# A change to a kernel

A Trainium2 kernel in raw Bass for eight cores. Each change is traced through the code before it is run; then its result is given, and at the end why.

## The inputs

The reference program's inputs, by name, type and shape, before any split over the cores:

~~~text
x: float32 [32, 128, 160]
ctx_2048: float32 [32, 128, 256]
L0_xattn_a1_wq: float32 [160, 1280]
L0_xattn_a1_wk: float32 [160, 1280]
L0_xattn_a1_wv: float32 [160, 1280]
L0_xattn_a1_wo: float32 [1280, 160]
L0_xattn_a1_bo: float32 [160]
L0_xattn_a2_wq: float32 [160, 1280]
L0_xattn_a2_wk: float32 [256, 1280]
L0_xattn_a2_wv: float32 [256, 1280]
L0_xattn_a2_wo: float32 [1280, 160]
L0_xattn_a2_bo: float32 [160]
L0_xattn_ff_w1: float32 [160, 1280]
L0_xattn_ff_b1: float32 [1280]
L0_xattn_ff_w2: float32 [640, 160]
L0_xattn_ff_b2: float32 [160]
L0_xattn_ln1_g: float32 [160]
L0_xattn_ln1_b: float32 [160]
L0_xattn_ln2_g: float32 [160]
L0_xattn_ln2_b: float32 [160]
L0_xattn_ln3_g: float32 [160]
L0_xattn_ln3_b: float32 [160]
L1_xattn_Wq: float32 [160, 160]
L1_xattn_Wk: float32 [160, 256]
L1_xattn_Wv: float32 [160, 256]
L1_xattn_Wk_ip: float32 [160, 256]
L1_xattn_Wv_ip: float32 [160, 256]
L1_xattn_Wo: float32 [160, 160]
L1_xattn_bo: float32 [160]
~~~

## The kernel

This version passes the check below. Parts that the changes do not touch are left out, as marked.

~~~python
from contextlib import ExitStack
import concourse.bass as bass
from concourse import mybir
F32 = mybir.dt.float32
F32R = mybir.dt.float32r
ACT = mybir.ActivationFunctionType
ALU = mybir.AluOpType
AX = mybir.AxisListType
CORES = 8
P = 128
B, N, C = 32 // CORES, 128, 160
T = B * N
CR = C - P
CTX = 256
KC = CTX // P
HEADS, DH = 20, 64
INNER = HEADS * DH
PAIRS = HEADS // 2
FF = 4 * C
FT = FF // P
EPS = 1e-5
SCALE = float(DH) ** -0.5
VCH = 512
VCHUNKS = -(-INNER // VCH)
H1, D1 = 20, 8
TEXT = 77
IP = N - TEXT
SCALE1 = float(D1) ** -0.5
QH = 32 // D1
Q1 = H1 // QH
W1 = B * Q1
SEGS = [(0, TEXT), (TEXT, N)]
GROUP_W = 2
OGROUPS = -(-Q1 // GROUP_W)
LAG_T, LAG_O = 3, 4
STEPS = PAIRS + LAG_O
UNITS = 2 * PAIRS
CTX_AT = 3
K_AHEAD = 2
V_LATE = {(0, 1): (0, 0), (0, 2): (0, 1), (0, 4): (1, 0), (0, 5): (1, 1), (0, 7): (2, 0), (0, 8): (2, 1), (1, 8): (2, 0), (1, 9): (2, 1)}
FILL_AT = STEPS - 2
KV_AT = {PAIRS + 2: 0, PAIRS + 3: 1}
WARM_UP = 30
LAG1_T, LAG1_V = 2, 4
QGROUP = VCH // P
GROUPS = W1 // QGROUP
KBD_SLOTS = 8
QUERY_AT = {4: 2, 6: 3}
K_STACKS = 2
HALF = INNER // 2
SLOTS = 8
# ... lines 52 to 61 left out
CHUNKS = weight_chunks()
EARLY = 12
LAYER_1 = 18
CONST_AT = 26
DVE_EARLY = 2
DVE_LOWS = range(14, 16)
POOL_FIRST = 14
CHUNKS_A_STEP = 2
T_BY_DVE = {(0, 1, 0)} | {(1, p, 0) for p in range(PAIRS)}
POOL_SKIPS = ((0, 0), (0, 6))
SPLIT_LATER = (2, 8)
HT = T // 2
KEYS_AT = {(0, FT - 2): (2,), (0, FT - 1): (3,), (1, 0): (4,)}
PARTS = [(0, 0, B), (1, 0, B), (2, 0, B // 2), (2, B // 2, B)]
def bank_tiles(projection, own):
    tiles = [(projection, 0, 0)]
    for a in range(2):
        for s in range(STEPS):
            if s < PAIRS and (a, s) != (0, 0) and (projection == "q" or a == 0 or s >= K_AHEAD):
                tiles.append((projection, a, s))
            if projection == "k" and a == 0 and PAIRS <= s < PAIRS + K_AHEAD:
                tiles.append(("k", 1, s - PAIRS))
            if (a, s) in V_LATE:
                tiles.append(("v", a, *V_LATE[a, s]))
        if a == 0:
            tiles += [("v", 1, c, j) for c in range(2) for j in range(2)]
    tiles += [("kv", b) for b in range(0 if projection == "q" else 1, B, 2)]
    tiles += [(own, h, t) for h in range(2) for t in range(FT)]
    return tiles
def places(tiles):
    return {t: i for i, t in enumerate(tiles)}
A_AT, B_AT = places(bank_tiles("q", "gate")), places(bank_tiles("k", "value"))
def v_slot(a, c):
    return (a + c) % 2
def build(nc, x_d, ctx_d, weights_d, rests_d, wo1, wo2, w2, b1_cols, rows, l1_kv, l1_wq, l1_wo, ident_d, mask_d, spread_d, out_d):
    es = ExitStack()
    with es:
        def sb(name, shape, dt=F32):
            return es.enter_context(nc.sbuf_tensor(name, shape, dt))
        def sem(name):
            return es.enter_context(nc.semaphore(name))
# ... lines 103 to 109 left out
        staging = sb("staging", [P, SLOTS * HALF])
# ... lines 111 to 114 left out
        row = sb("row", [P, 10, C])
        b1c = sb("b1c", [P, 2 * FT])
        ident = sb("ident", [P, P])
        mask = sb("mask", [P, QH + 2 + Q1 * 32])
        spread = sb("spread", [P, OGROUPS, P])
        minus_half, eps_t = sb("minus_half", [P, B]), sb("eps_t", [P, B])
        warm = sb("warm", [P, 2])
        zero = warm[:, 0:1]
        head_mask, seg_mask, sum_cols = mask[:, 0:QH], mask[:, QH:QH + 2], mask[:, QH + 2:QH + 2 + Q1 * 32]
        xc = sb("xc", [P, B, C])
        xb = sb("xb", [P, B, C])
        n_hi = sb("n_hi", [P, T], F32R)
# ... lines 127 to 131 left out
        V = sb("V", [P, 2, B, VCH])
        prob = sb("prob", [P, 2, 2, T])
        pT = sb("pT", [P, 2, T])
# ... lines 135 to 141 left out
        vz = sb("vz", [P, B * CTX + CTX])
        ctx_raw = vz[:, 0:B * CTX].rearrange("p (b d) -> p b d", b=B)
        EXT = C + 2 * CR
        n_ext = prob[:, :, :, :].rearrange("p a h n -> p (a h n)")[:, 0:B * EXT].rearrange("p (b c) -> p b c", b=B)
        v_flat = V[:, :, :, :].rearrange("p a b n -> p (a b n)")
# ... lines 147 to 153 left out
        UNIT = Q1 * P
        kv_raw = [t[:, :, :].rearrange("p k n -> p (k n)")[:, UNIT:UNIT + 2 * C] for t in (qT, kT)]
# ... lines 156 to 162 left out
        c_text, c_ip = (staging[:, i * KC * T:(i + 1) * KC * T].rearrange("p (k b n) -> p k b n", k=KC, b=B) for i in range(2))
        kT1 = staging[:, 2 * KC * T:2 * KC * T + W1 * N]
        wo3_at = 2 * KC * T + W1 * N
        wo3 = staging[:, wo3_at:wo3_at + OGROUPS * C].rearrange("p (k n) -> p k n", n=C)
        vx = [vz[:, i * H1 * 32:(i + 1) * H1 * 32] for i in range(2)]
        kbd = [split[name][i][:, k * T:(k + 1) * T] for name in ("k1", "v1") for i in range(2) for k in range(2)]
        qT1 = c_all[:, :, :, :].rearrange("p s k n -> p (s k) n")
        prob1 = prob[:, :, :, :].rearrange("p a h (q n) -> p (a h) q n", q=QH)
        wq_main = strB[:, 0:C]
        assert 2 * T + UNIT <= 2 * KC * T
        xT = staging[:, 0:T]
        xTr = staging[0:CR, T:2 * T]
        oT1 = v_flat[:, 0:2 * OGROUPS * N].rearrange("p (b k n) -> p b k n", b=2, k=OGROUPS)
        rden1 = v_flat[:, 2 * OGROUPS * N:2 * OGROUPS * N + N]
        o_raw = v_flat[:, 2 * OGROUPS * N + N:2 * OGROUPS * N + N + OGROUPS * N]
        pA, pB, pS0, pS1, pT_, pO, pY0, pY1 = (es.enter_context(nc.psum_tensor(n, [P, 512], F32)) for n in
                                               ("pA", "pB", "pS0", "pS1", "pT_", "pO", "pY0", "pY1"))
        pS = [pS0, pS1]
# ... lines 181 to 184 left out
        pT1 = [pT_, pY0]
        qT_at = [pY0 if j < 2 else pB for j in range(GROUPS)]
        y1 = pA[:, 0:C]
        o1 = [bank[:, 0:OGROUPS * N] for bank in (pO, pY1)]
        sums1 = [bank[:, OGROUPS * N:OGROUPS * N + N] for bank in (pO, pY1)]
        r1 = pA[:, 0:OGROUPS * N]
        r1_last = [bank[:, 0:N] for bank in (pB, pT_, pY0)]
        def yout(b):
            return pY[b // 2][:, (b % 2) * C:(b % 2) * C + C]
        ident_in, ln1_in, rows_in, const_in, ctx_in, wA_in, wB_in, kv1_in, stored = (
# ... lines 195 to 210 left out
            sem(n) for n in ("xT_full", "xT_done", "khi_done", "k_split", "kT_full", "kT1_done", "kbd_done", "v1_done"))
        q_full, qhi_done, q_split, qT_full, qT1_done = (
            sem(n) for n in ("q_full", "qhi_done", "q_split", "qT_full", "qT1_done"))
        s1_full, mx1_done, sub1_done, e1_done, t1_full, t1_done, av1_full, r1_done, r1_full, o_copied, o1_done, vx_zero = (
            sem(n) for n in ("s1_full", "mx1_done", "sub1_done", "e1_done", "t1_full", "t1_done", "av1_full", "r1_done",
                             "r1_full", "o_copied", "o1_done", "vx_zero"))
        y1_full, x3_done, wo3_in = sem("y1_full"), sem("x3_done"), sem("wo3_in")
        block = es.enter_context(nc.Block())
        def slot(i):
            name, part, c0, c1 = CHUNKS[i]
            k = i % SLOTS
            return staging[0:3 * CR if part == "rest" else P, k * HALF:k * HALF + c1 - c0]
# ... lines 223 to 235 left out
        def _(sp_eng):
            def load(i):
                name, part, c0, c1 = CHUNKS[i]
                if i >= SLOTS:
                    sp_eng.wait_ge(lo_done[i % SLOTS], i // SLOTS)
                if part == "rest":
                    source = rests_d[name][:, c0:c1]
                else:
                    k0 = 0 if part == "main" else part * P
                    source = weights_d[name][k0:k0 + P, c0:c1]
                sp_eng.dma_start(slot(i), source).then_inc(stage_in[i % SLOTS], 16)
            for i in range(2):
                sp_eng.dma_start(xc[:, 2 * i:2 * i + 2, :],
                                 x_d[2 * i:2 * i + 2].rearrange("b p c -> p b c")).then_inc(x_in[i], 16)
            sp_eng.wait_ge(x_in[0], 16)
            for i in range(EARLY):
                load(i)
            sp_eng.dma_start(ctx_raw, ctx_d.rearrange("b p d -> p b d")).then_inc(ctx_in, 16)
            for i in range(EARLY, LAYER_1):
                load(i)
            sp_eng.dma_start(wo[0][:, :, :], wo1.rearrange("(t p) n -> p t n", p=P)).then_inc(wA_in, 16)
            sp_eng.dma_start(row[:, 2:10, :], rows[2:10].unsqueeze(0).broadcast_to([P, 8, C])).then_inc(rows_in, 16)
            for i in range(LAYER_1, len(CHUNKS)):
                load(i)
                if i == CONST_AT:
                    sp_eng.dma_start(mask[:, :], mask_d).then_inc(const_in, 16)
                    sp_eng.dma_start(spread[:, :, :], spread_d).then_inc(const_in, 16)
                    sp_eng.dma_start(b1c[:, :], b1_cols).then_inc(const_in, 16)
                    sp_eng.dma_start(kv_w1[:, :], l1_kv[1]).then_inc(kv1_in, 16)
                if CHUNKS[i][0] == "k2" and i + 1 < len(CHUNKS) and CHUNKS[i + 1][0] == "v2":
                    sp_eng.dma_start(wo[1][:, :, :], wo2.rearrange("(t p) n -> p t n", p=P)).then_inc(wB_in, 16)
            sp_eng.wait_ge(y_full, 1)
            sp_eng.dma_start(wo[0][:, 0:FT, :], w2.rearrange("(t p) n -> p t n", p=P)).then_inc(wA_in, 16)
            sp_eng.dma_start(kv_w0, l1_kv[0]).then_inc(wA_in, 16)
            for k in range(SLOTS):
                sp_eng.wait_ge(lo_done[k], len(range(k, len(CHUNKS), SLOTS)))
            sp_eng.dma_start(wo3, l1_wo.rearrange("k p n -> p k n")).then_inc(wo3_in, 16)
            sp_eng.wait_ge(y_full, 2)
            sp_eng.dma_start(wq_main, l1_wq[0:P]).then_inc(wB_in, 16)
            sp_eng.dma_start(rest1[:, :], l1_wq[P:C]).then_inc(wB_in, 16)
            for b in range(B):
                sp_eng.wait_ge(x3_done, b + 1)
                sp_eng.dma_start(out_d[b], xc[:, b, :]).then_inc(stored, 16)
            sp_eng.wait_ge(stored, 16 * B)
        @block.gpsimd
        def _(pool):
# ... lines 282 to 285 left out
            def low(i):
                pool.wait_ge(hi_done[i % SLOTS], i // SLOTS + 1)
                rest = CHUNKS[i][1] == "rest"
                if rest:
                    pool.wait_ge(lo_done[(i - 1) % SLOTS], (i - 1) // SLOTS + 1)
                lo, values, hi = lo_operands(i)
                pool.tensor_tensor(lo, values, hi, ALU.subtract).then_inc(lo_done[i % SLOTS], 1)
                if rest:
                    pool.wait_ge(lo_done[i % SLOTS], i // SLOTS + 1)
            def root(k):
                n, b0, b1 = PARTS[k]
                pool.wait_ge(mv_ready, B * n + b1)
                pool.tensor_tensor(rstd[:, 0, b0:b1], mv[:, b0:b1, 1], eps_t[:, b0:b1], ALU.add).then_inc(var_eps, 1)
                pool.wait_ge(var_eps, k + 1)
                pool.tensor_tensor(rstd[:, 1, b0:b1], rstd[:, 0, b0:b1], minus_half[:, b0:b1], ALU.pow).then_inc(rstd_ready, 1)
            def residual(f):
                if f == 0:
                    pool.wait_ge(rows_in, 16)
                    for arrived in x_in:
                        pool.wait_ge(arrived, 16)
                else:
                    pool.wait_ge(x_done, f + 1 if f == 3 else f)
                pool.tensor_tensor(xb[:, :, :], xc[:, :, :],
                                   row[:, 6 + f, :].unsqueeze(1).broadcast_to([P, B, C]), ALU.add).then_inc(xb_ready, 1)
# ... lines 310 to 315 left out
            def context_parts(kc):
                if kc == 0:
                    for k in range(SLOTS):
                        pool.wait_ge(lo_done[k], len(range(k, len(CHUNKS), SLOTS)))
                    pool.wait_ge(c_ready, 1)
                for c, (s0, s1), (z0, z1) in ((c_text, SEGS[0], SEGS[1]), (c_ip, SEGS[1], SEGS[0])):
                    pool.tensor_tensor(
                        c[:, kc, :, s0:s1],
                        c_hi[:, kc, :].bitcast(F32).rearrange("p (b n) -> p b n", b=B)[:, :, s0:s1],
                        c_lo[:, kc, :].bitcast(F32).rearrange("p (b n) -> p b n", b=B)[:, :, s0:s1], ALU.add)
                    pool.memset(c[:, kc, :, z0:z1], 0.0).then_inc(cm_ready, 1)
# ... lines 327 to 331 left out
            for a in range(2):
                for p in range(PAIRS):
# ... lines 334 to 340 left out
                        context_parts(p - 4)
                    if (a, p) == (1, 7):
                        pool.wait_ge(cT_full, KC)
                        pool.memset(vz[:, :], 0.0).then_inc(vx_zero, 1)
                if a == 0:
                    residual(1)
                    root(1)
            def key_halves(b):
# ... lines 349 to 356 left out
                pool.tensor_tensor(stack[:, :, 0:4:2, :].bitcast(F32R), k,
                                   zero.unsqueeze(2).unsqueeze(3).broadcast_to([P, Q1, 2, 32]), ALU.add).then_inc(khi_done, 1)
                pool.wait_ge(khi_done, b + 1)
                pool.tensor_tensor(stack[:, :, 1:4:2, :], k, stack[:, :, 0:4:2, :], ALU.subtract).then_inc(k_split, 1)
            def value_parts(b):
                pool.wait_ge(vx_zero, 1)
                if b >= 2:
                    pool.wait_ge(av1_full, Q1 * (b - 1))
                for first in range(GROUP_W):
                    count = len(range(first, Q1, GROUP_W))
                    v = kv_raw[b][:, C:2 * C].rearrange("p (g h d) -> p g h d", h=QH, d=D1)[:, first::GROUP_W]
                    for sg in range(2):
                        to = vx[b % 2].rearrange("p (g h r) -> p g h r", h=QH, r=32)[:, first::GROUP_W]
                        r0 = (2 * first + sg) * D1
                        last = pool.tensor_tensor(to[:, :, :, r0:r0 + D1], v,
                                                  seg_mask[:, sg:sg + 1].unsqueeze(2).unsqueeze(3).broadcast_to([P, count, QH, D1]),
                                                  ALU.mult)
                last.then_inc(v1_done, 1)
            def block_keys(w):
                pool.wait_ge(kT1_done, w // QGROUP + 1)
                if w >= KBD_SLOTS:
                    pool.wait_ge(s1_full, w - KBD_SLOTS + 1)
                pool.tensor_tensor(kbd[w % KBD_SLOTS].rearrange("p (h n) -> p h n", h=QH),
                                   kT1[:, w * N:(w + 1) * N].unsqueeze(1).broadcast_to([P, QH, N]),
                                   head_mask.unsqueeze(2).broadcast_to([P, QH, N]), ALU.mult).then_inc(kbd_done, 1)
            for b in range(K_STACKS):
                key_halves(b)
            for k in range(2, 4):
                root(k)
            residual(2)
            for b in range(K_STACKS, B):
                key_halves(b)
            pool.wait_ge(const_in, 16 * 3)
            for w in range(KBD_SLOTS):
                block_keys(w)
                if w == 1:
                    value_parts(0)
            value_parts(1)
            residual(3)
            for w in range(KBD_SLOTS, W1):
                block_keys(w)
                if w in (Q1 + LAG1_V + KBD_SLOTS - 1, W1 - 1):
                    value_parts(2 if w < W1 - 1 else 3)
        @block.scalar
        def _(act):
            def high(i):
                act.wait_ge(stage_in[i % SLOTS], 16 * (i // SLOTS + 1))
                nc.scalar.activation(hi_part(i), slot(i), ACT.Copy).then_inc(hi_done[i % SLOTS], 1)
            def norm_halves(k):
                n, b0, b1 = PARTS[k]
                t = slice(b0 * N, b1 * N)
                act.wait_ge(nT_full, 2 * k + 1)
                nc.scalar.activation(n_hi[:, t], norm_banks[k][0][:, t], ACT.Copy).then_inc(nhi_done, 1)
                act.wait_ge(nT_full, 2 * k + 2)
# ... lines 411 to 488 left out
            def key_copy(j):
                act.wait_ge(kT_full, j + 1)
                nc.scalar.activation(kT1[:, j * T:(j + 1) * T], pS[j % 2][:, :], ACT.Copy).then_inc(kT1_done, 1)
            nc.scalar.activation(warm[:, 1:2], warm[:, 0:1], ACT.Gelu)
            def gate(h, t):
                k = h * FT + t
                act.wait_ge(a_full, A_AT["gate", h, t] + 1)
                if k == 0:
                    act.wait_ge(const_in, 16 * 3)
                if k >= 2:
                    act.wait_ge(b_done, B_AT["value", (k - 2) // FT, (k - 2) % FT] + 1)
                nc.scalar.activation(gl[:, k % 2, 0:HT], pA[:, 0:HT], ACT.Gelu, bias=b1c[:, FT + t:FT + t + 1]).then_inc(a_done, 1)
                for j in KEYS_AT.get((h, t), ()):
                    key_copy(j)
            def input_copies(i):
                act.wait_ge(xT_full, i + 1)
                t = slice(i * HT, (i + 1) * HT)
                nc.scalar.activation(xT[:, t], x_banks[i][:, 0:HT], ACT.Copy)
                nc.scalar.activation(xTr[:, t], x_banks[i][0:CR, HT:T], ACT.Copy).then_inc(xT_done, 1)
            def query_copy(j):
                act.wait_ge(qT_full, j + 1)
                if j >= 4:
                    act.wait_ge(s1_full, QGROUP * (j - 3))
                nc.scalar.activation(qT1[:, j % 4, :], qT_at[j][:, :], ACT.Copy).then_inc(qT1_done, 1)
# ... lines 513 to 532 left out
                if t == 2:
                    query_copy(0)
            nc.scalar.activation(warm[:, 1:2], warm[:, 0:1], ACT.Exp)
            for s in range(W1 + LAG1_V + 2):
                w = s - LAG1_T
                if 0 <= w < W1:
                    act.wait_ge(t1_full, w + 1)
                    if w >= 2:
                        act.wait_ge(av1_full, w - 1)
                    nc.scalar.activation(pT[:, w % 2, :], pT1[w % 2][:, :], ACT.Copy).then_inc(t1_done, 1)
                w = s
                if w < W1:
                    act.wait_ge(sub1_done, w + 1)
                    nc.scalar.activation(prob1[:, w % 4, :, :], prob1[:, w % 4, :, :], ACT.Exp).then_inc(e1_done, 1)
                if s == 1:
                    input_copies(1)
# ... lines 549 to 551 left out
                if s < W1 and s % QGROUP == 1 and s // QGROUP + 1 < GROUPS:
                    query_copy(s // QGROUP + 1)
                b, at = divmod(s - (Q1 - 1) - LAG1_V - 1, Q1)
                if at == 0 and 0 <= b < B:
                    act.wait_ge(r1_done, b + 1)
                    if b >= 1:
                        act.wait_ge(o1_done, b)
                    nc.scalar.activation(o_raw, o1[b % 2], ACT.Copy).then_inc(o_copied, 1)
        @block.tensor
        def _(pe):
            def mm(out, l, r, start, stop):
                return nc.tensor.matmul(out, l, r, start=start, stop=stop, skip_group_check=True)
            waited = set()
            def weights_ready(name, cols):
                for i, (n, _, c0, c1) in enumerate(CHUNKS):
                    if n == name and c0 < cols.stop and cols.start < c1 and i not in waited:
                        waited.add(i)
                        pe.wait_ge(lo_done[i % SLOTS], i // SLOTS + 1)
            def terms(name, cols, toks, by_token):
# ... lines 571 to 783 left out
            def window_scores(w):
                pe.wait_ge(kbd_done, w + 1)
                pe.wait_ge(qT1_done, w // QGROUP + 1)
                if w < 2:
                    pe.wait_ge(q_split, w + 1)
                else:
                    pe.wait_ge(sub1_done, w - 1)
                mm(pS[w % 2][:, :], qT1[:, w // QGROUP % 4, w % QGROUP * N:(w % QGROUP + 1) * N], kbd[w % KBD_SLOTS],
                   True, True).then_inc(s1_full, 1)
# ... lines 793 to 813 left out
                        window_scores(w)
                if t == 4:
                    query_transposes(1)
            for s in range(W1 + LAG1_V + 3):
                if 2 <= s < W1:
                    window_scores(s)
                if 1 < s < W1 and s % QGROUP == 1 and s // QGROUP + 1 < GROUPS:
# ... lines 821 to 829 left out
                if 0 <= w < W1:
# ... lines 831 to 833 left out
                    if w >= 2:
                        pe.wait_ge(t1_done, w - 1)
                    for h in range(QH):
                        last = nc.tensor.transpose(pT1[w % 2][:, h * N:(h + 1) * N], prob1[:, w % 4, h, :], ident[:, :])
                    last.then_inc(t1_full, 1)
                w = s - LAG1_V
                if 0 <= w < W1:
                    b, g = divmod(w, Q1)
                    k, first = divmod(g, GROUP_W)
                    pe.wait_ge(t1_done, w + 1)
                    pe.wait_ge(v1_done, b + 1)
                    if g == 0:
                        if b >= 2:
                            pe.wait_ge(o1_done, b - 1)
                        if b == 1:
                            pe.wait_ge(q_split, B)
                    for h in range(QH):
                        z = (g * QH + h) * 32
                        mm(o1[b % 2][32 * h:32 * h + 32, k * N:(k + 1) * N], vx[b % 2][:, z:z + 32],
                           pT[:, w % 2, h * N:(h + 1) * N], g == 0, first == GROUP_W - 1)
                    for h in range(QH):
                        last = mm(sums1[b % 2][32 * h:32 * h + 32, :], sum_cols[:, g * 32:g * 32 + 32],
                                  pT[:, w % 2, h * N:(h + 1) * N], False, g == Q1 - 1)
                    last.then_inc(av1_full, 1)
                b, at = divmod(s - (Q1 - 1) - LAG1_V - 1, Q1)
                if at == 0 and 0 <= b < B:
                    pe.wait_ge(r1_done, b + 1)
                    if b >= 1:
                        pe.wait_ge(x3_done, b)
                    for k in range(OGROUPS):
                        if b == B - 1:
                            mm(r1_last[k], spread[:, k, :], rden1, True, True).then_inc(r1_full, 1)
                        else:
                            last = mm(r1[:, k * N:(k + 1) * N], spread[:, k, :], rden1, True, True)
                    if b < B - 1:
                        last.then_inc(r1_full, 1)
                b, at = divmod(s - (Q1 - 1) - LAG1_V - 3, Q1)
                if at == 0 and 0 <= b < B:
                    if b == 0:
                        pe.wait_ge(wo3_in, 16)
                    for k in range(OGROUPS):
                        pe.wait_ge(o1_done, b + 1 + (k if b == B - 1 else 0))
                        last = mm(y1, oT1[:, b % 2, k, :], wo3[:, k, :], k == 0, k == OGROUPS - 1)
                    last.then_inc(y1_full, 1)
        @block.vector
        def _(dve):
            def low(i):
                dve.wait_ge(hi_done[i % SLOTS], i // SLOTS + 1)
                lo, raw, hi = lo_operands(i)
                nc.vector.tensor_tensor(lo, raw, hi, ALU.subtract).then_inc(lo_done[i % SLOTS], 1)
            def high(i):
                dve.wait_ge(stage_in[i % SLOTS], 16 * (i // SLOTS + 1))
                if CHUNKS[i][0] == "w1" and CHUNKS[i - 1][0] != "w1":
                    dve.wait_ge(a_full, A_AT["q", 0, PAIRS - 1] + 1)
                nc.vector.tensor_copy(hi_part(i), slot(i)).then_inc(hi_done[i % SLOTS], 1)
# ... lines 889 to 1025 left out
            def hidden(h, t):
                k = h * FT + t
                dve.wait_ge(b_full, B_AT["value", h, t] + 1)
                dve.wait_ge(a_done, A_AT["gate", h, t] + 1)
                nc.vector.scalar_tensor_tensor(out=hT[:, t, h * HT:(h + 1) * HT], in0=pB[:, 0:HT], scalar=b1c[:, t:t + 1],
                                               in1=gl[:, k % 2, 0:HT], op0=ALU.add, op1=ALU.mult).then_inc(b_done, 1)
            def query_lows(b):
                dve.wait_ge(qhi_done, 2 * (b // 2) + 2 if b >= 2 else b + 1)
                q = q_at[b].rearrange("p (g d) -> p g d", g=Q1).unsqueeze(2).broadcast_to([P, Q1, 2, 32])
                stack = q_stack[b]
                nc.vector.tensor_tensor(stack[:, :, 2:4, :], q, stack[:, :, 0:2, :], ALU.subtract).then_inc(q_split, 1)
            def shift(w):
# ... lines 1038 to 1040 left out
                for sg, (s0, s1) in enumerate(SEGS):
                    nc.vector.tensor_reduce(top[:, sg, :], sc[:, :, s0:s1], AX.X, ALU.max, negate=True).then_inc(mx1_done, 1)
                if w >= 4:
                    dve.wait_ge(t1_full, w - 3)
                for sg, (s0, s1) in enumerate(SEGS):
                    dve.wait_ge(mx1_done, 2 * w + sg + 1)
                    last = nc.vector.tensor_tensor(prob1[:, w % 4, :, s0:s1], sc[:, :, s0:s1],
                                                   top[:, sg, :].unsqueeze(2).broadcast_to([P, QH, s1 - s0]), ALU.add)
                last.then_inc(sub1_done, 1)
            def sums_inverted(b):
                dve.wait_ge(av1_full, Q1 * (b + 1))
                if b >= 1:
                    dve.wait_ge(r1_full, b)
                nc.vector.reciprocal(rden1, sums1[b % 2]).then_inc(r1_done, 1)
            def attended(b):
                dve.wait_ge(o_copied, b + 1)
                if b >= 2:
                    dve.wait_ge(y1_full, b - 1)
                if b < B - 1:
                    dve.wait_ge(r1_full, b + 1)
                    nc.vector.tensor_tensor(oT1[:, b % 2, :, :].rearrange("p k n -> p (k n)"), o_raw, r1,
                                            ALU.mult).then_inc(o1_done, 1)
                else:
                    for k in range(OGROUPS):
                        dve.wait_ge(r1_full, b + 1 + k)
                        nc.vector.tensor_tensor(oT1[:, b % 2, k, :], o_raw[:, k * N:(k + 1) * N], r1_last[k],
                                                ALU.mult).then_inc(o1_done, 1)
            def result(b):
                dve.wait_ge(xb_ready, 4)
                dve.wait_ge(y1_full, b + 1)
                nc.vector.tensor_tensor(xc[:, b, :], y1, xb[:, b, :], ALU.add).then_inc(x3_done, 1)
            dve.wait_ge(const_in, 16 * 3)
            for t in range(FT):
                hidden(0, t)
                if t == 0:
# ... lines 1076 to 1086 left out
            for s in range(W1 + LAG1_V + 4):
                if 2 <= s < W1:
                    shift(s)
                if s in QUERY_AT:
                    query_lows(QUERY_AT[s])
                b, at = divmod(s - (Q1 - 1) - LAG1_V, Q1)
                if at == 0 and 0 <= b < B:
                    sums_inverted(b)
                b, at = divmod(s - (Q1 - 1) - LAG1_V - 2, Q1)
                if at == 0 and 0 <= b < B:
                    attended(b)
                b, at = divmod(s - (Q1 - 1) - LAG1_V - 4, Q1)
                if at == 0 and 0 <= b < B:
                    result(b)
def kernel(**inputs):
    import numpy as np
    import concourse.bacc as bacc
    from concourse.bass_utils import run_bass_kernel_spmd as run
    def f(name):
        return np.asarray(inputs[name])
# ... lines 1107 to 1114 left out
    rows = ["L0_xattn_ln1_g", "L0_xattn_ln1_b", "L0_xattn_ln2_g", "L0_xattn_ln2_b", "L0_xattn_ln3_g", "L0_xattn_ln3_b",
            "L0_xattn_a1_bo", "L0_xattn_a2_bo", "L0_xattn_ff_b2", "L1_xattn_bo"]
    a["rows"] = np.stack([f(r) for r in rows])
    kv = [np.concatenate([f(f"L1_xattn_Wk{s}").T, f(f"L1_xattn_Wv{s}").T], axis=1).reshape(KC, P, 2 * C) for s in ("", "_ip")]
    a["l1_kv"] = np.concatenate(kv, axis=2)
    a["l1_wq"] = f("L1_xattn_Wq").T
    heads_wo = f("L1_xattn_Wo").T.reshape(Q1, QH, D1, C)
    wo3 = np.zeros((OGROUPS, QH, GROUP_W, 2, D1, C), np.float32)
    for g in range(Q1):
        wo3[g // GROUP_W, :, g % GROUP_W] = heads_wo[g][:, None]
    a["l1_wo"] = wo3.reshape(OGROUPS, P, C)
    heads = np.arange(P)[:, None] % 32 // D1 == np.arange(QH)[None, :]
    text = np.arange(P)[:, None] < TEXT
    sums = np.zeros((P, Q1, 32), bool)
    sums[:, 0, 2 * Q1:] = True
    spread = np.zeros((QH, 32, OGROUPS, QH, GROUP_W, 2, D1), np.float32)
    for g in range(Q1):
        for sg in range(2):
            sums[:, g, 2 * g + sg] = (text if sg == 0 else ~text)[:, 0]
            for h in range(QH):
                spread[h, 2 * g + sg, g // GROUP_W, h, g % GROUP_W, sg] = 1.0
    a["mask"] = np.concatenate([heads, text, ~text, sums.reshape(P, Q1 * 32)], axis=1).astype(np.float32)
    a["spread"] = spread.reshape(P, OGROUPS, P)
    a["ident"] = np.eye(P, dtype=np.float32)
    nc = bacc.Bacc("TRN2", target_bir_lowering=False, num_devices=1)
    arrays, aps = {}, {}
    for name, v in a.items():
        arrays[f"in_{name}"] = v = np.ascontiguousarray(v)
        shape = (B, *v.shape[1:]) if name in ("x", "ctx") else v.shape
        aps[name] = nc.dram_tensor(f"in_{name}", shape, mybir.dt.from_np(v.dtype), kind="ExternalInput").ap()
    out = nc.dram_tensor("out", (B, N, C), F32, kind="ExternalOutput").ap()
    build(nc, aps["x"], aps["ctx"], {n: aps[n] for n in split}, {n: aps[n + "_rest"] for n in split if n + "_rest" in aps},
          aps["wo1"], aps["wo2"], aps["w2"], aps["b1_cols"], aps["rows"], aps["l1_kv"], aps["l1_wq"], aps["l1_wo"],
          aps["ident"], aps["mask"], aps["spread"], out)
    per_core = [{n: v[c * B:(c + 1) * B] if n in ("in_x", "in_ctx") else v for n, v in arrays.items()} for c in range(CORES)]
    r = run(nc, per_core, core_ids=list(range(CORES)))
    return np.concatenate([r.results[c]["out"] for c in range(CORES)], axis=0)
~~~

## The check

Each version is built for the chip and then run in the instruction-level simulator with its race detector on. The run must end, and the outputs must be finite and agree with the reference within bounds. A version can fail by a data race, a semaphore race, a deadlock, NaN or inf, wrong values, a read of memory that it has not written, or a refusal by the build. The simulator fills memory that was never written with NaN and refuses most reads of bytes that still belong to an earlier tile.

## Change 1, to the kernel above

~~~diff
--- before.py
+++ after.py
@@ -30,8 +30,10 @@
 Q1 = H1 // QH
 W1 = B * Q1
 SEGS = [(0, TEXT), (TEXT, N)]
-GROUP_W = 2
-OGROUPS = -(-Q1 // GROUP_W)
+VW = 2 * D1 + 2
+FIRST_HEADS = P // D1
+OPARTS = [(b, 0, H1) for b in range(B - 1)] + [(B - 1, 0, FIRST_HEADS), (B - 1, FIRST_HEADS, H1)]
+LAST = len(OPARTS) - 1
 LAG_T, LAG_O = 3, 4
 STEPS = PAIRS + LAG_O
 UNITS = 2 * PAIRS
@@ -93,7 +95,7 @@
 A_AT, B_AT = places(bank_tiles("q", "gate")), places(bank_tiles("k", "value"))
 def v_slot(a, c):
     return (a + c) % 2
-def build(nc, x_d, ctx_d, weights_d, rests_d, wo1, wo2, w2, b1_cols, rows, l1_kv, l1_wq, l1_wo, ident_d, mask_d, spread_d, out_d):
+def build(nc, x_d, ctx_d, weights_d, rests_d, wo1, wo2, w2, b1_cols, rows, l1_kv, l1_wq, l1_wo, ident_d, mask_d, out_d):
     es = ExitStack()
     with es:
         def sb(name, shape, dt=F32):
@@ -115,12 +117,11 @@
         row = sb("row", [P, 10, C])
         b1c = sb("b1c", [P, 2 * FT])
         ident = sb("ident", [P, P])
-        mask = sb("mask", [P, QH + 2 + Q1 * 32])
-        spread = sb("spread", [P, OGROUPS, P])
+        mask = sb("mask", [P, QH + 2])
         minus_half, eps_t = sb("minus_half", [P, B]), sb("eps_t", [P, B])
         warm = sb("warm", [P, 2])
         zero = warm[:, 0:1]
-        head_mask, seg_mask, sum_cols = mask[:, 0:QH], mask[:, QH:QH + 2], mask[:, QH + 2:QH + 2 + Q1 * 32]
+        head_mask, seg_mask = mask[:, 0:QH], mask[:, QH:QH + 2]
         xc = sb("xc", [P, B, C])
         xb = sb("xb", [P, B, C])
         n_hi = sb("n_hi", [P, T], F32R)
@@ -163,8 +164,8 @@
         c_text, c_ip = (staging[:, i * KC * T:(i + 1) * KC * T].rearrange("p (k b n) -> p k b n", k=KC, b=B) for i in range(2))
         kT1 = staging[:, 2 * KC * T:2 * KC * T + W1 * N]
         wo3_at = 2 * KC * T + W1 * N
-        wo3 = staging[:, wo3_at:wo3_at + OGROUPS * C].rearrange("p (k n) -> p k n", n=C)
-        vx = [vz[:, i * H1 * 32:(i + 1) * H1 * 32] for i in range(2)]
+        wo3 = staging[:, wo3_at:wo3_at + 2 * C].rearrange("p (k n) -> p k n", n=C)
+        vx = [vz[:, i * H1 * VW:(i + 1) * H1 * VW].rearrange("p (h r) -> p h r", r=VW) for i in range(2)]
         kbd = [split[name][i][:, k * T:(k + 1) * T] for name in ("k1", "v1") for i in range(2) for k in range(2)]
         qT1 = c_all[:, :, :, :].rearrange("p s k n -> p (s k) n")
         prob1 = prob[:, :, :, :].rearrange("p a h (q n) -> p (a h) q n", q=QH)
@@ -172,9 +173,12 @@
         assert 2 * T + UNIT <= 2 * KC * T
         xT = staging[:, 0:T]
         xTr = staging[0:CR, T:2 * T]
-        oT1 = v_flat[:, 0:2 * OGROUPS * N].rearrange("p (b k n) -> p b k n", b=2, k=OGROUPS)
-        rden1 = v_flat[:, 2 * OGROUPS * N:2 * OGROUPS * N + N]
-        o_raw = v_flat[:, 2 * OGROUPS * N + N:2 * OGROUPS * N + N + OGROUPS * N]
+        oT1 = v_flat[:, 0:2 * 2 * N].rearrange("p (b k n) -> p b k n", b=2, k=2)
+        o_raw = v_flat[:, 4 * N:4 * N + H1 * VW].rearrange("p (h r) -> p h r", r=VW)
+        scaled_at = 4 * N + H1 * VW
+        o_scaled = v_flat[:, scaled_at:scaled_at + 2 * C].rearrange("p (h s d) -> p h s d", s=2, d=D1)
+        o_sum = v_flat[:, scaled_at + 2 * C:scaled_at + 3 * C]
+        rden1 = v_flat[:, scaled_at + 3 * C:scaled_at + 3 * C + 2 * H1].rearrange("p (h s) -> p h s", s=2)
         pA, pB, pS0, pS1, pT_, pO, pY0, pY1 = (es.enter_context(nc.psum_tensor(n, [P, 512], F32)) for n in
                                                ("pA", "pB", "pS0", "pS1", "pT_", "pO", "pY0", "pY1"))
         pS = [pS0, pS1]
@@ -185,10 +189,10 @@
         pT1 = [pT_, pY0]
         qT_at = [pY0 if j < 2 else pB for j in range(GROUPS)]
         y1 = pA[:, 0:C]
-        o1 = [bank[:, 0:OGROUPS * N] for bank in (pO, pY1)]
-        sums1 = [bank[:, OGROUPS * N:OGROUPS * N + N] for bank in (pO, pY1)]
-        r1 = pA[:, 0:OGROUPS * N]
-        r1_last = [bank[:, 0:N] for bank in (pB, pT_, pY0)]
+        o1 = [bank[:, 0:H1 * VW].rearrange("p (h r) -> p h r", r=VW) for bank in (pO, pY1)]
+        oT_main = pA[:, 2 * P:2 * P + N]
+        def oT_rest(b):
+            return pA[0:CR, 2 * P + N:2 * P + 2 * N] if b < B - 1 else pB[0:CR, 0:N]
         def yout(b):
             return pY[b // 2][:, (b % 2) * C:(b % 2) * C + C]
         ident_in, ln1_in, rows_in, const_in, ctx_in, wA_in, wB_in, kv1_in, stored = (
@@ -211,9 +215,10 @@
             sem(n) for n in ("xT_full", "xT_done", "khi_done", "k_split", "kT_full", "kT1_done", "kbd_done", "v1_done"))
         q_full, qhi_done, q_split, qT_full, qT1_done = (
             sem(n) for n in ("q_full", "qhi_done", "q_split", "qT_full", "qT1_done"))
-        s1_full, mx1_done, sub1_done, e1_done, t1_full, t1_done, av1_full, r1_done, r1_full, o_copied, o1_done, vx_zero = (
+        s1_full, mx1_done, sub1_done, e1_done, t1_full, t1_done, av1_full, r1_done, o_copied, o_mul, o_added = (
             sem(n) for n in ("s1_full", "mx1_done", "sub1_done", "e1_done", "t1_full", "t1_done", "av1_full", "r1_done",
-                             "r1_full", "o_copied", "o1_done", "vx_zero"))
+                             "o_copied", "o_mul", "o_added"))
+        oT1_full, oT1_done, vx_sums = sem("oT1_full"), sem("oT1_done"), sem("vx_sums")
         y1_full, x3_done, wo3_in = sem("y1_full"), sem("x3_done"), sem("wo3_in")
         block = es.enter_context(nc.Block())
         def slot(i):
@@ -259,7 +264,6 @@
                 load(i)
                 if i == CONST_AT:
                     sp_eng.dma_start(mask[:, :], mask_d).then_inc(const_in, 16)
-                    sp_eng.dma_start(spread[:, :, :], spread_d).then_inc(const_in, 16)
                     sp_eng.dma_start(b1c[:, :], b1_cols).then_inc(const_in, 16)
                     sp_eng.dma_start(kv_w1[:, :], l1_kv[1]).then_inc(kv1_in, 16)
                 if CHUNKS[i][0] == "k2" and i + 1 < len(CHUNKS) and CHUNKS[i + 1][0] == "v2":
@@ -269,7 +273,8 @@
             sp_eng.dma_start(kv_w0, l1_kv[0]).then_inc(wA_in, 16)
             for k in range(SLOTS):
                 sp_eng.wait_ge(lo_done[k], len(range(k, len(CHUNKS), SLOTS)))
-            sp_eng.dma_start(wo3, l1_wo.rearrange("k p n -> p k n")).then_inc(wo3_in, 16)
+            sp_eng.dma_start(wo3[:, 0, :], l1_wo[0:P]).then_inc(wo3_in, 16)
+            sp_eng.dma_start(wo3[0:CR, 1, :], l1_wo[P:C]).then_inc(wo3_in, 16)
             sp_eng.wait_ge(y_full, 2)
             sp_eng.dma_start(wq_main, l1_wq[0:P]).then_inc(wB_in, 16)
             sp_eng.dma_start(rest1[:, :], l1_wq[P:C]).then_inc(wB_in, 16)
@@ -341,7 +346,11 @@
                         context_parts(p - 4)
                     if (a, p) == (1, 7):
                         pool.wait_ge(cT_full, KC)
-                        pool.memset(vz[:, :], 0.0).then_inc(vx_zero, 1)
+                        pool.wait_ge(const_in, 16 * 2)
+                        for i in range(2):
+                            last = pool.tensor_tensor(vx[i][:, :, 2 * D1:VW], seg_mask.unsqueeze(1).broadcast_to([P, H1, 2]),
+                                                      zero.unsqueeze(2).broadcast_to([P, H1, 2]), ALU.add)
+                        last.then_inc(vx_sums, 1)
                 if a == 0:
                     residual(1)
                     root(1)
@@ -359,19 +368,25 @@
                 pool.wait_ge(khi_done, b + 1)
                 pool.tensor_tensor(stack[:, :, 1:4:2, :], k, stack[:, :, 0:4:2, :], ALU.subtract).then_inc(k_split, 1)
             def value_parts(b):
-                pool.wait_ge(vx_zero, 1)
                 if b >= 2:
                     pool.wait_ge(av1_full, Q1 * (b - 1))
-                for first in range(GROUP_W):
-                    count = len(range(first, Q1, GROUP_W))
-                    v = kv_raw[b][:, C:2 * C].rearrange("p (g h d) -> p g h d", h=QH, d=D1)[:, first::GROUP_W]
-                    for sg in range(2):
-                        to = vx[b % 2].rearrange("p (g h r) -> p g h r", h=QH, r=32)[:, first::GROUP_W]
-                        r0 = (2 * first + sg) * D1
-                        last = pool.tensor_tensor(to[:, :, :, r0:r0 + D1], v,
-                                                  seg_mask[:, sg:sg + 1].unsqueeze(2).unsqueeze(3).broadcast_to([P, count, QH, D1]),
-                                                  ALU.mult)
+                v = kv_raw[b][:, C:2 * C].rearrange("p (h d) -> p h d", d=D1)
+                for sg in range(2):
+                    last = pool.tensor_tensor(vx[b % 2][:, :, sg * D1:(sg + 1) * D1], v,
+                                              seg_mask[:, sg:sg + 1].unsqueeze(2).broadcast_to([P, H1, D1]), ALU.mult)
                 last.then_inc(v1_done, 1)
+            def divided(i):
+                b, h0, h1 = OPARTS[i]
+                pool.wait_ge(r1_done, i + 1)
+                pool.wait_ge(o_copied, i + 1)
+                pool.tensor_tensor(o_scaled[:, h0:h1, :, :],
+                                   o_raw[:, h0:h1, 0:2 * D1].rearrange("p h (s d) -> p h s d", s=2),
+                                   rden1[:, h0:h1, :].unsqueeze(3).broadcast_to([P, h1 - h0, 2, D1]), ALU.mult).then_inc(o_mul, 1)
+                pool.wait_ge(o_mul, i + 1)
+                if i >= 1:
+                    pool.wait_ge(oT1_full, i)
+                pool.tensor_tensor(o_sum[:, h0 * D1:h1 * D1].rearrange("p (h d) -> p h d", d=D1), o_scaled[:, h0:h1, 0, :],
+                                   o_scaled[:, h0:h1, 1, :], ALU.add).then_inc(o_added, 1)
             def block_keys(w):
                 pool.wait_ge(kT1_done, w // QGROUP + 1)
                 if w >= KBD_SLOTS:
@@ -386,7 +401,7 @@
             residual(2)
             for b in range(K_STACKS, B):
                 key_halves(b)
-            pool.wait_ge(const_in, 16 * 3)
+            pool.wait_ge(const_in, 16 * 2)
             for w in range(KBD_SLOTS):
                 block_keys(w)
                 if w == 1:
@@ -395,8 +410,13 @@
             residual(3)
             for w in range(KBD_SLOTS, W1):
                 block_keys(w)
-                if w in (Q1 + LAG1_V + KBD_SLOTS - 1, W1 - 1):
-                    value_parts(2 if w < W1 - 1 else 3)
+                if w == Q1 + LAG1_V + KBD_SLOTS - 1:
+                    value_parts(2)
+                if w == Q1 + LAG1_V + KBD_SLOTS:
+                    divided(0)
+            value_parts(3)
+            for i in range(1, LAST):
+                divided(i)
         @block.scalar
         def _(act):
             def high(i):
@@ -494,7 +514,7 @@
                 k = h * FT + t
                 act.wait_ge(a_full, A_AT["gate", h, t] + 1)
                 if k == 0:
-                    act.wait_ge(const_in, 16 * 3)
+                    act.wait_ge(const_in, 16 * 2)
                 if k >= 2:
                     act.wait_ge(b_done, B_AT["value", (k - 2) // FT, (k - 2) % FT] + 1)
                 nc.scalar.activation(gl[:, k % 2, 0:HT], pA[:, 0:HT], ACT.Gelu, bias=b1c[:, FT + t:FT + t + 1]).then_inc(a_done, 1)
@@ -533,7 +553,26 @@
                 if t == 2:
                     query_copy(0)
             nc.scalar.activation(warm[:, 1:2], warm[:, 0:1], ACT.Exp)
+            def attended_copy(i):
+                b, h0, h1 = OPARTS[i]
+                act.wait_ge(av1_full, Q1 * b + h1 // QH)
+                if i >= 1:
+                    act.wait_ge(o_mul, i)
+                nc.scalar.activation(o_raw[:, h0:h1, :], o1[b % 2][:, h0:h1, :], ACT.Copy).then_inc(o_copied, 1)
+            def turned_copies(i):
+                b, h0, h1 = OPARTS[i]
+                act.wait_ge(oT1_full, i + 1)
+                if b >= 2:
+                    act.wait_ge(y1_full, b - 1)
+                if h0 == 0:
+                    last = nc.scalar.activation(oT1[:, b % 2, 0, :], oT_main, ACT.Copy)
+                if h1 == H1:
+                    last = nc.scalar.activation(oT1[0:CR, b % 2, 1, :], oT_rest(b), ACT.Copy)
+                last.then_inc(oT1_done, 1)
             for s in range(W1 + LAG1_V + 2):
+                b, at = divmod(s - (Q1 - 1) - LAG1_V - 4, Q1)
+                if at == 0 and 0 <= b < B - 1:
+                    turned_copies(b)
                 w = s - LAG1_T
                 if 0 <= w < W1:
                     act.wait_ge(t1_full, w + 1)
@@ -552,11 +591,12 @@
                 if s < W1 and s % QGROUP == 1 and s // QGROUP + 1 < GROUPS:
                     query_copy(s // QGROUP + 1)
                 b, at = divmod(s - (Q1 - 1) - LAG1_V - 1, Q1)
-                if at == 0 and 0 <= b < B:
-                    act.wait_ge(r1_done, b + 1)
-                    if b >= 1:
-                        act.wait_ge(o1_done, b)
-                    nc.scalar.activation(o_raw, o1[b % 2], ACT.Copy).then_inc(o_copied, 1)
+                if at == 0 and 0 <= b < B - 1:
+                    attended_copy(b)
+                if s == W1 + LAG1_V - 1:
+                    attended_copy(LAST - 1)
+            for i in (LAST - 1, LAST):
+                turned_copies(i)
         @block.tensor
         def _(pe):
             def mm(out, l, r, start, stop):
@@ -814,6 +854,25 @@
                         window_scores(w)
                 if t == 4:
                     query_transposes(1)
+            def turned(i):
+                b, h0, h1 = OPARTS[i]
+                pe.wait_ge(o_added, i + 1)
+                if b >= 1:
+                    pe.wait_ge(x3_done, b)
+                if h0 == 0:
+                    last = nc.tensor.transpose(oT_main, o_sum[:, 0:P], ident[:, :])
+                if h1 == H1:
+                    last = nc.tensor.transpose(oT_rest(b), o_sum[:, P:C], ident[:, :])
+                last.then_inc(oT1_full, 1)
+            def y1_product(i):
+                b, h0, h1 = OPARTS[i]
+                if i == 0:
+                    pe.wait_ge(wo3_in, 16 * 2)
+                pe.wait_ge(oT1_done, i + 1)
+                if h0 == 0:
+                    mm(y1, oT1[:, b % 2, 0, :], wo3[:, 0, :], True, False)
+                if h1 == H1:
+                    mm(y1, oT1[0:CR, b % 2, 1, :], wo3[0:CR, 1, :], False, True).then_inc(y1_full, 1)
             for s in range(W1 + LAG1_V + 3):
                 if 2 <= s < W1:
                     window_scores(s)
@@ -839,42 +898,29 @@
                 w = s - LAG1_V
                 if 0 <= w < W1:
                     b, g = divmod(w, Q1)
-                    k, first = divmod(g, GROUP_W)
                     pe.wait_ge(t1_done, w + 1)
                     pe.wait_ge(v1_done, b + 1)
+                    if w == 0:
+                        pe.wait_ge(vx_sums, 1)
                     if g == 0:
                         if b >= 2:
-                            pe.wait_ge(o1_done, b - 1)
+                            pe.wait_ge(o_copied, b - 1)
+                            pe.wait_ge(r1_done, b - 1)
                         if b == 1:
                             pe.wait_ge(q_split, B)
                     for h in range(QH):
-                        z = (g * QH + h) * 32
-                        mm(o1[b % 2][32 * h:32 * h + 32, k * N:(k + 1) * N], vx[b % 2][:, z:z + 32],
-                           pT[:, w % 2, h * N:(h + 1) * N], g == 0, first == GROUP_W - 1)
-                    for h in range(QH):
-                        last = mm(sums1[b % 2][32 * h:32 * h + 32, :], sum_cols[:, g * 32:g * 32 + 32],
-                                  pT[:, w % 2, h * N:(h + 1) * N], False, g == Q1 - 1)
+                        last = mm(o1[b % 2][:, g * QH + h, :], pT[:, w % 2, h * N:(h + 1) * N], vx[b % 2][:, g * QH + h, :],
+                                  True, True)
                     last.then_inc(av1_full, 1)
-                b, at = divmod(s - (Q1 - 1) - LAG1_V - 1, Q1)
-                if at == 0 and 0 <= b < B:
-                    pe.wait_ge(r1_done, b + 1)
-                    if b >= 1:
-                        pe.wait_ge(x3_done, b)
-                    for k in range(OGROUPS):
-                        if b == B - 1:
-                            mm(r1_last[k], spread[:, k, :], rden1, True, True).then_inc(r1_full, 1)
-                        else:
-                            last = mm(r1[:, k * N:(k + 1) * N], spread[:, k, :], rden1, True, True)
-                    if b < B - 1:
-                        last.then_inc(r1_full, 1)
                 b, at = divmod(s - (Q1 - 1) - LAG1_V - 3, Q1)
-                if at == 0 and 0 <= b < B:
-                    if b == 0:
-                        pe.wait_ge(wo3_in, 16)
-                    for k in range(OGROUPS):
-                        pe.wait_ge(o1_done, b + 1 + (k if b == B - 1 else 0))
-                        last = mm(y1, oT1[:, b % 2, k, :], wo3[:, k, :], k == 0, k == OGROUPS - 1)
-                    last.then_inc(y1_full, 1)
+                if at == 0 and 0 <= b < B - 1:
+                    turned(b)
+                b, at = divmod(s - (Q1 - 1) - LAG1_V - 4, Q1)
+                if at == 0 and 0 <= b < B - 1:
+                    y1_product(b)
+            for i in (LAST - 1, LAST):
+                turned(i)
+                y1_product(i)
         @block.vector
         def _(dve):
             def low(i):
@@ -1047,29 +1093,27 @@
                     last = nc.vector.tensor_tensor(prob1[:, w % 4, :, s0:s1], sc[:, :, s0:s1],
                                                    top[:, sg, :].unsqueeze(2).broadcast_to([P, QH, s1 - s0]), ALU.add)
                 last.then_inc(sub1_done, 1)
-            def sums_inverted(b):
-                dve.wait_ge(av1_full, Q1 * (b + 1))
-                if b >= 1:
-                    dve.wait_ge(r1_full, b)
-                nc.vector.reciprocal(rden1, sums1[b % 2]).then_inc(r1_done, 1)
-            def attended(b):
-                dve.wait_ge(o_copied, b + 1)
-                if b >= 2:
-                    dve.wait_ge(y1_full, b - 1)
-                if b < B - 1:
-                    dve.wait_ge(r1_full, b + 1)
-                    nc.vector.tensor_tensor(oT1[:, b % 2, :, :].rearrange("p k n -> p (k n)"), o_raw, r1,
-                                            ALU.mult).then_inc(o1_done, 1)
-                else:
-                    for k in range(OGROUPS):
-                        dve.wait_ge(r1_full, b + 1 + k)
-                        nc.vector.tensor_tensor(oT1[:, b % 2, k, :], o_raw[:, k * N:(k + 1) * N], r1_last[k],
-                                                ALU.mult).then_inc(o1_done, 1)
+            def sums_inverted(i):
+                b, h0, h1 = OPARTS[i]
+                dve.wait_ge(av1_full, Q1 * b + h1 // QH)
+                if 1 <= i < LAST:
+                    dve.wait_ge(o_mul, i)
+                nc.vector.reciprocal(rden1[:, h0:h1, :], o1[b % 2][:, h0:h1, 2 * D1:VW]).then_inc(r1_done, 1)
+            def divided(i):
+                b, h0, h1 = OPARTS[i]
+                dve.wait_ge(r1_done, i + 1)
+                nc.vector.tensor_tensor(o_scaled[:, h0:h1, :, :],
+                                        o1[b % 2][:, h0:h1, 0:2 * D1].rearrange("p h (s d) -> p h s d", s=2),
+                                        rden1[:, h0:h1, :].unsqueeze(3).broadcast_to([P, h1 - h0, 2, D1]),
+                                        ALU.mult).then_inc(o_mul, 1)
+                dve.wait_ge(o_mul, i + 1)
+                nc.vector.tensor_tensor(o_sum[:, h0 * D1:h1 * D1].rearrange("p (h d) -> p h d", d=D1), o_scaled[:, h0:h1, 0, :],
+                                        o_scaled[:, h0:h1, 1, :], ALU.add).then_inc(o_added, 1)
             def result(b):
                 dve.wait_ge(xb_ready, 4)
                 dve.wait_ge(y1_full, b + 1)
                 nc.vector.tensor_tensor(xc[:, b, :], y1, xb[:, b, :], ALU.add).then_inc(x3_done, 1)
-            dve.wait_ge(const_in, 16 * 3)
+            dve.wait_ge(const_in, 16 * 2)
             for t in range(FT):
                 hidden(0, t)
                 if t == 0:
@@ -1089,15 +1133,17 @@
                     shift(s)
                 if s in QUERY_AT:
                     query_lows(QUERY_AT[s])
-                b, at = divmod(s - (Q1 - 1) - LAG1_V, Q1)
-                if at == 0 and 0 <= b < B:
+                b, at = divmod(s - (Q1 - 1) - LAG1_V - 1, Q1)
+                if at == 0 and 0 <= b < B - 1:
                     sums_inverted(b)
-                b, at = divmod(s - (Q1 - 1) - LAG1_V - 2, Q1)
-                if at == 0 and 0 <= b < B:
-                    attended(b)
-                b, at = divmod(s - (Q1 - 1) - LAG1_V - 4, Q1)
-                if at == 0 and 0 <= b < B:
+                if s == W1 + LAG1_V - 1:
+                    sums_inverted(LAST - 1)
+                b, at = divmod(s - (Q1 - 1) - LAG1_V - 5, Q1)
+                if at == 0 and 0 <= b < B - 1:
                     result(b)
+            sums_inverted(LAST)
+            divided(LAST)
+            result(B - 1)
 def kernel(**inputs):
     import numpy as np
     import concourse.bacc as bacc
@@ -1118,23 +1164,10 @@
     kv = [np.concatenate([f(f"L1_xattn_Wk{s}").T, f(f"L1_xattn_Wv{s}").T], axis=1).reshape(KC, P, 2 * C) for s in ("", "_ip")]
     a["l1_kv"] = np.concatenate(kv, axis=2)
     a["l1_wq"] = f("L1_xattn_Wq").T
-    heads_wo = f("L1_xattn_Wo").T.reshape(Q1, QH, D1, C)
-    wo3 = np.zeros((OGROUPS, QH, GROUP_W, 2, D1, C), np.float32)
-    for g in range(Q1):
-        wo3[g // GROUP_W, :, g % GROUP_W] = heads_wo[g][:, None]
-    a["l1_wo"] = wo3.reshape(OGROUPS, P, C)
+    a["l1_wo"] = f("L1_xattn_Wo").T
     heads = np.arange(P)[:, None] % 32 // D1 == np.arange(QH)[None, :]
     text = np.arange(P)[:, None] < TEXT
-    sums = np.zeros((P, Q1, 32), bool)
-    sums[:, 0, 2 * Q1:] = True
-    spread = np.zeros((QH, 32, OGROUPS, QH, GROUP_W, 2, D1), np.float32)
-    for g in range(Q1):
-        for sg in range(2):
-            sums[:, g, 2 * g + sg] = (text if sg == 0 else ~text)[:, 0]
-            for h in range(QH):
-                spread[h, 2 * g + sg, g // GROUP_W, h, g % GROUP_W, sg] = 1.0
-    a["mask"] = np.concatenate([heads, text, ~text, sums.reshape(P, Q1 * 32)], axis=1).astype(np.float32)
-    a["spread"] = spread.reshape(P, OGROUPS, P)
+    a["mask"] = np.concatenate([heads, text, ~text], axis=1).astype(np.float32)
     a["ident"] = np.eye(P, dtype=np.float32)
     nc = bacc.Bacc("TRN2", target_bir_lowering=False, num_devices=1)
     arrays, aps = {}, {}
@@ -1145,7 +1178,7 @@
     out = nc.dram_tensor("out", (B, N, C), F32, kind="ExternalOutput").ap()
     build(nc, aps["x"], aps["ctx"], {n: aps[n] for n in split}, {n: aps[n + "_rest"] for n in split if n + "_rest" in aps},
           aps["wo1"], aps["wo2"], aps["w2"], aps["b1_cols"], aps["rows"], aps["l1_kv"], aps["l1_wq"], aps["l1_wo"],
-          aps["ident"], aps["mask"], aps["spread"], out)
+          aps["ident"], aps["mask"], out)
     per_core = [{n: v[c * B:(c + 1) * B] if n in ("in_x", "in_ctx") else v for n, v in arrays.items()} for c in range(CORES)]
     r = run(nc, per_core, core_ids=list(range(CORES)))
     return np.concatenate([r.results[c]["out"] for c in range(CORES)], axis=0)
~~~

### Trace

1. Hunks in the order of the diff.
 - Constants: `GROUP_W`, `OGROUPS` go; `VW`=18, `FIRST_HEADS`=16, `OPARTS`=[(0,0,20),(1,0,20),(2,0,20),(3,0,16),(3,16,20)], `LAST`=4 come.
 - `spread`, `sum_cols` go; `mask` becomes [128,6].
 - `wo3`, `vx`, `oT1`, `o_raw` are re-laid; `o_scaled`, `o_sum`, a [P,20,2] `rden1` are new.
 - PSUM: `o1` is 360 columns of pO or pY1; `oT_main` is pA[256:384]; `oT_rest` is pA[384:512] or pB; `r1`, `sums1` go.
 - Semaphores: `r1_full`, `o1_done`, `vx_zero` go; `o_mul`, `o_added`, `oT1_full`, `oT1_done`, `vx_sums` come.
 - SP: two DMAs for `wo3`; `const_in` now reaches 32.
 - Pool: sum columns at (1,7), new `value_parts`, `divided(0..3)`.
 - ACT: `attended_copy`, `turned_copies`. PE: token-major AV products, `turned`, `y1_product`. DVE: `sums_inverted(0..4)`, `divided(4)`.
 - Host: plain `l1_wo`, shorter mask.

2. Sizes. `vx` takes 2·20·18=720 of the 1280 columns of `vz`. The `v_flat` regions end at 512+360+320+160+40=1392 of 4096, inside the first 2048-column half. `o1` takes 360·4=1440 bytes, within one 2 KiB bank. `l1_wo` is [160,160], loaded as 128 and 32 rows, and `y1_product` reads exactly `wo3[:,0]` and `wo3[0:CR,1]`. Nothing unwritten is read there, since `pe.wait_ge(wo3_in, 16 * 2)` covers both.

3. Is every column of `vx` written without the memset? Columns 16:18 come from the (1,7) block, 0:16 from the two `value_parts` products. PE waits `v1_done` b+1 and, for w=0, `vx_sums` 1. The overlay with `ctx_raw` keeps `pool.wait_ge(cT_full, KC)`. The early `const_in` wait at (1,7) cannot hold back a chunk: `context_parts(0)` already waits for all `lo_done`, and SP issues the mask DMA at chunk 26 with no later dependence. The line selecting its step is partly left out, but the `p - 4` call stands before that block.

4. AV arithmetic. `mm(o1[b % 2][:, g * QH + h, :], pT[...], vx[...], True, True)`: contraction over 128 keys, output [128 queries,18]. Each product is a complete group of its own. The Trainium skill's PSUM page says a first matmul clears bits over the bank, not data, so earlier heads keep their results.

5. The pA accumulation. For b=0..2 both transposes come before y1's two products. For b=3, `y1_product(3)` opens y1 in pA, and `turned(4)` transposes into pB. The open group's bits survive, so `False, True` adds. `y1_full` counts 1, 2, 3 for i=0,1,2 and 4 for i=4, which matches `result(b)`.

6. Can the engines block each other? `turned(0)` stands at PE s=11 and needs `o_added` 1. Pool's `divided(0)` follows `block_keys(17)`, needing `s1_full` 10 (PE s=9), and `value_parts(2)`, needing `av1_full` 5 (PE s=8). DVE and ACT supply `r1_done`, `o_copied` at s=9. `turned_copies(0)` at ACT s=12 needs `oT1_full` 1, and PE's `y1_product(0)` at s=12 needs that copy. `result(0)` is at DVE s=13. Middle trip: `turned(1)` s=16 needs `divided(1)`, behind `value_parts(3)`, which needs `av1_full` 10 (PE s=13). Last: `turned(2)` s=21, then the four calls after the loop. No cycle appears.

7. Readers of the o1 bank, first trip. DVE: `dve.wait_ge(av1_full, Q1 * b + h1 // QH)` then `reciprocal(..., o1[0][:, 0:20, 16:18])`, at `av1_full` 5. ACT: `act.wait_ge(av1_full, Q1 * b + h1 // QH)` then the copy of `o1[0]`, also at 5. The old ACT copy had `act.wait_ge(r1_done, b + 1)`, which put it behind the reciprocal; that wait is gone. For i=0 neither `o_mul` wait applies. The two engines may read pO together. By the skill's PSUM page, two engines on one bank and quadrant collide, reads against reads included. Whether the detector counts read with read is not visible, so a pairing with a write is sought next.

8. The split of b=3. `attended_copy(3)` waits 15+16//4=19 increments of `av1_full`, i.e. windows up to w=18, then ACT reads `o1[1][:, 0:16, :]` in pY1 at its s=23. DVE's `sums_inverted(3)` waits for the same 19 and reads pY1 as well. Window 19 is issued by PE at s=23 and writes `o1[1][:, 16:20, :]`, the same pY1, all partitions.

9. Does a line hold window 19 back until those reads end? Its AV waits are `t1_done` 20 and `v1_done` 4. `t1_done` 20 comes from ACT's s=21 copy, before `attended_copy(3)`. The `o_copied`/`r1_done` waits stand under `if g == 0`; w=19 has g=4. `y1_product(2)` at s=22 waits `oT1_done` 3, from ACT s=22, again earlier. In the other direction, the readers' 19 does not include window 19. So PE writes and ACT or DVE reads of one bank are unordered. Columns differ (0:288 against 288:360), but the same page says a different address in the same bank and quadrant still collides. This one stays open: a PSUM bank conflict.

10. `o_mul` and `o_added` gain two incrementing engines. Pool's `divided(3)` waits `o_mul` 4 after its own multiply. DVE's `divided(4)` also increments `o_mul`, and its waits are `av1_full` 20 and `r1_done` 5; `sums_inverted(4)` skips the `o_mul` wait because of `1 <= i < LAST`. DVE last observed `o_mul` 3. So DVE's increment can supply the 4 that Pool waits for, letting Pool's add read `o_scaled` too early. After `o_mul` 5, DVE's add can likewise supply `o_added` 4, on which `turned(3)` reads `o_sum[:, 0:128]`. This is a semaphore race, at a later point than step 9.

11. Reuse of the small buffers. `rden1[16:20]` is last read by Pool's `divided(2)`; DVE's `o_mul` 3 covers it. DVE's overwrite of `o_scaled[16:20]` follows `o_added` 3 through `y1_full` 3 in `result(2)`, and `o_sum[128:160]` likewise. `oT1` slot reuse is covered by `act.wait_ge(y1_full, b - 1)`. `divided(4)` has one PSUM input and one SBUF input, which is legal for DVE.

12. Weighing. Shapes, arithmetic and progress hold. Two ordering faults remain. The bank sharing on `o1` comes earliest (possibly read against read in pO at s=9, then window 19's write against the reads of part 3 in pY1). The doubly incremented `o_mul` and `o_added` come just afterwards, in the tail. The forecast is a data race on the PSUM bank, with the semaphore race as the main alternative, should the detector judge PSUM by exact columns.

Verdict before the run: it fails with a data race (chance of passing: 6 in 100).

### Result

The version failed with a data race.

~~~text
PsumBankConflict: PSUM bank conflict (core 0): Activation READ(pO) and the earlier DVE READ(pO) both use PSUM bank 5, partitions 0-31, and nothing orders them: the earlier instruction is DVE instruction #295 and engine Activation is only synchronized with DVE instructions through #294.
Prior Instruction I-3693 : DVE Reciprocal wait:S[av1_full]>=5 out=[dt.float32@V_set+1352:[[4096, 128], [1, 40]]] in=[dt.float32@pO_set+16:[[512, 128], [18, 20], [1, 2]]]  update:S[r1_done]++1
Current Instruction I-1037 : ACT Activation wait:S[av1_full]>=5 out=[dt.float32@V_set+512:[[4096, 128], [1, 360]]] in=[dt.float32@pO_set:[[512, 128], [1, 360]], 0, 1, 0] func=ActivationFunctionType.Copy  update:S[o_copied]++1
~~~

## Trying a fix

Step 7 found this: DVE #295, the reciprocal, and `attended_copy(0)` both read pO, bank 5, at `av1_full` 5. ACT needs `r1_done` back. Steps 9 and 10 name what remains: window 19 must follow part 3's reads, and DVE's last part must follow Pool's `o_mul` 4 and `o_added` 4.

~~~diff
--- before.py
+++ after.py
@@ -557,4 +557,5 @@
                 b, h0, h1 = OPARTS[i]
                 act.wait_ge(av1_full, Q1 * b + h1 // QH)
+                act.wait_ge(r1_done, i + 1)
                 if i >= 1:
                     act.wait_ge(o_mul, i)
@@ -903,4 +904,7 @@
                     if w == 0:
                         pe.wait_ge(vx_sums, 1)
+                    if w == W1 - 1:
+                        pe.wait_ge(o_copied, LAST)
+                        pe.wait_ge(r1_done, LAST)
                     if g == 0:
                         if b >= 2:
@@ -1097,5 +1101,5 @@
                 b, h0, h1 = OPARTS[i]
                 dve.wait_ge(av1_full, Q1 * b + h1 // QH)
-                if 1 <= i < LAST:
+                if i >= 1:
                     dve.wait_ge(o_mul, i)
                 nc.vector.reciprocal(rden1[:, h0:h1, :], o1[b % 2][:, h0:h1, 2 * D1:VW]).then_inc(r1_done, 1)
@@ -1108,4 +1112,5 @@
                                         ALU.mult).then_inc(o_mul, 1)
                 dve.wait_ge(o_mul, i + 1)
+                dve.wait_ge(o_added, i)
                 nc.vector.tensor_tensor(o_sum[:, h0 * D1:h1 * D1].rearrange("p (h d) -> p h d", d=D1), o_scaled[:, h0:h1, 0, :],
                                         o_scaled[:, h0:h1, 1, :], ALU.add).then_inc(o_added, 1)
~~~

ACT now reads each part after DVE's reciprocal, and window 19 follows both reads. DVE's last part waits for `o_mul` 4, which also implies `o_copied` 4, and its add waits for `o_added` 4. The new risk is a deadlock, but part 3 needs only window 18 and Pool's part 2, both before window 19. A hidden ordering fault in left-out lines remains possible; a pass is likely. Chance of passing: 83 in 100.

The patched version passed the check.

The run confirms that the four edits together pass; it tested none alone, nor was the patched version run on a chip. The patch cures the fault. It gives up window 19 overlapping part 3's reads of pY1, and DVE's last reciprocal overlapping Pool's part 3 multiply. `pe.wait_ge(r1_done, LAST)` adds nothing: `o_copied` 4 already implies it through the restored ACT wait.

## Why change 1 failed

The rule comes from the PSUM page and the message: two engines may not use one bank and quadrant unordered, reads included. In the passing kernel `act.wait_ge(r1_done, b + 1)` put the ACT copy after the reciprocal; the change dropped that line.

A chip is exposed too: the PSUM page measured ScalarE and VectorE reads of one bank and quadrant raising the error on every execute in which the two streams were made to overlap, and such colliding reads mostly return wrong data. This kernel on a chip: not run.

The trace in hindsight. Step 7 decided it. Its open doubt, whether the detector counts read against read, is settled: it does.

Steps 8 and 9 hold on recount, but the failing run stopped earlier, so that pair was never reported. Step 10's doubly incremented `o_mul` and `o_added` were not reported either. The patched version orders both, so its pass does not show what the detector would have said of them.

Among the pairs in pY1 that went unnamed is that of ACT's copy of part 3 and DVE's reciprocal of part 4, which skipped the `o_mul` wait. The `o_mul` 4 wait of the patched version orders it as well.

Step 3 rested partly on the left-out line that selects `context_parts`.

To carry over. When a change removes a wait between two engines that use the same PSUM bank in the same quadrant, check that another wait still orders them: there, two reads that only the same matmul count releases conflict as surely as a read and a write.
